# Channel normalisation and two residual attention layers over image batches

A Trainium2 kernel in raw Bass, and a series of changes to it. Each change is traced through the code, then its result is given.

The kernel takes eight batch elements of 256 channels by 1024 pixels through two attention layers. For each one, `xn` is loaded, centred on a mean product, squared on the scalar engine, and multiplied by `rstd`, which lives in `o[:, 1, :]`; the tensor engine then projects `xn` to queries, keys and values. Each of two head groups runs a row phase, which finds the minima of the negated scores and the sums of exponentials, and a column phase, which forms the probabilities. The `SIDES` tables place the second layer of the previous batch and the normalisation of the next batch between these tiles. Every engine has its own queue, and `need` waits on semaphores that count a fixed credit per batch.

## The inputs

The reference program's inputs, by name, type and shape:

~~~text
x: float32 [8, 256, 32, 32]
L0_conv_gamma: float32 [1, 256, 1, 1]
L0_conv_w_qkv: float32 [768, 256]
L0_conv_w_out: float32 [256, 256]
L0_conv_cpb_w0: float32 [64, 2]
L0_conv_cpb_b0: float32 [64]
L0_conv_cpb_w1: float32 [64, 64]
L0_conv_cpb_b1: float32 [64]
L0_conv_cpb_w2: float32 [8, 64]
L0_conv_cpb_b2: float32 [8]
L1_conv_Wf: float32 [32, 256]
L1_conv_bf: float32 [32]
L1_conv_Wg: float32 [32, 256]
L1_conv_bg: float32 [32]
L1_conv_Wh: float32 [256, 256]
L1_conv_bh: float32 [256]
L1_conv_gamma: float32 [1]
~~~

## The kernel

This version passes the check below. Parts that the changes do not touch are left out, as marked.

~~~python
from contextlib import ExitStack
import numpy as np
import concourse.bass as bass
from concourse import mybir
ALU = mybir.AluOpType
ACT = mybir.ActivationFunctionType
AX_X = mybir.AxisListType.X
F32 = mybir.dt.float32
F32R = mybir.dt.float32r
P = 128
HD = 32
HG = P // HD
EPS = 1e-5
LEAK = 0.1
BIG = 3.0e38
BIASED = 3
HP = HG // 2
P_SLOTS = 5
PV_LAG = 2
def two_layer_attention(nc, x, mlp_in, rel_in, wqkv_in, gamma_in, ident_in, wout_in, wh_in, wfg_in, bfg_in,
                        bh, gamma1, out):
    B, C, H, W = x.shape
    N = H * W
    KC = C // P
    NT = N // P
    HALF = 512
    NHALF = N // HALF
    G = C // P
    ROWS = P // W
    DY, DX = 2 * H - 1, 2 * W - 1
    NA = H + (NT - 1) * ROWS
    D0 = mlp_in.shape[0] // 2
    SCALE = HD ** -0.5
    KS = 3 * HD
    TG = NHALF * NT
    x_dram = x.rearrange("b (k p) h w -> b p k (h w)", p=P)
    out_dram = out.rearrange("b (k p) h w -> b p k (h w)", p=P)
    table_dram = nc.dram_tensor("bias_table", [G * HG, DY * DX], F32)
    q_dram = nc.dram_tensor("q_parts", [2, HG, HD, N], F32)
    k_dram = nc.dram_tensor("k_parts", [2, HG, HD, N], F32)
    lines_dram = nc.dram_tensor("bias_lines", [G, W, HG, DY, W], F32)
    with ExitStack() as ctx:
        def sb(name, shape, dt=F32):
            return ctx.enter_context(nc.sbuf_tensor(name, shape, dt))
        def sem(name):
            return ctx.enter_context(nc.semaphore(name))
        psum = ctx.enter_context(nc.psum_tensor("psum", [P, 8, HALF], F32))
        def pair(bank):
            return psum[:, bank:bank + 2, :].rearrange("p a b -> p (a b)")
# ... lines 50 to 60 left out
        bias_lines = sb("bias_lines_sb", [P, G * HG, NA * W])
        xn = sb("xn", [P, KC, N])
        st = sb("st", [P, 2, N], F32R)
        q_stack = sb("q_stack", [KS + 2, G, NHALF, HG, HALF], F32R)
        k_stack = sb("k_stack", [KS + 2, G, HG, N], F32R)
        vT = sb("vT", [P, NT, C])
        nmax = sb("nmax", [P, HG * NT])
        rowsum = sb("rowsum", [P, HG * NT])
        lnsum = sb("lnsum", [P, HG * NT])
        invsum = sb("invsum", [P, HG * NT])
        shift = sb("shift", [P, HG * NT])
        shift_hi = sb("shift_hi", [P, HG * NT], F32R)
        shift_parts = sb("shift_parts", [P, NHALF, 2, HG * NT // NHALF])
        shift_rows = sb("shift_rows", [HG * NT, NHALF, P], F32R)
        biased = sb("biased", [P, BIASED, N])
        probs = sb("probs", [P, P_SLOTS, 2, HALF])
        o = sb("o", [P, G, N])
        x1 = sb("x1", [P, KC, N])
        fg_stack = sb("fg_stack", [KS, 2, N], F32R)
        nmax1 = sb("nmax1", [P, NT])
        l1 = sb("l1", [P, NT])
        rl1 = sb("rl1", [P, NT])
        squares = st[:].bitcast(F32)
        lnvar = o[:, 1, :]
        rstd = o[:, 1, :]
        attn1 = (probs[:, 0].rearrange("p h n -> p (h n)"), probs[:, 1].rearrange("p h n -> p (h n)"), o[:, 1, :])
        hT = probs[:, 2:4].rearrange("p s h n -> p (s h n)").rearrange("p (t c) -> p t c", c=C)
        HS = 4
        hs = probs[:, 4].rearrange("p h n -> p (h n)").rearrange("p (s c) -> p s c", c=C)
        HPT = G * HG
        MROWS = (DY + 1) // 2
        MSTEPS = 4
        MC = MROWS * DX // MSTEPS
        assert MC * MSTEPS == MROWS * DX and MC <= HALF and 2 * D0 == P
        rel_sb = x1[:].rearrange("p k n -> p (k n)")[0:4, 0:MROWS * DX]
        table_sb = probs[:, 0:2].rearrange("p s h n -> p (s h n)")[0:2 * HPT, 0:MROWS * DX]
        sum1 = biased[:, 0, 0:2 * MC].rearrange("p (s n) -> p s n", s=2)
        hidden1, sum2, hidden2 = (probs[:, 2 + i].rearrange("p h n -> p (h n)")[:, 0:2 * MC]
                                  .rearrange("p (s n) -> p s n", s=2) for i in range(3))
        mlp = o[:, 0, 0:mlp_in.shape[1]]
        w1T, w2T = mlp[:, 0:P], mlp[:, P:P + 2 * HPT]
        b1_col, b2_col = mlp[:, P + 2 * HPT:P + 2 * HPT + 1], mlp[0:2 * HPT, P + 2 * HPT + 1:P + 2 * HPT + 2]
        w0T = mlp[0:4, P + 2 * HPT + 3:2 * P + 2 * HPT + 3]
        b0_col = mlp[:, P + 2 * HPT + 2:P + 2 * HPT + 3]
        mlp_loaded = sem("mlp_loaded")
        ones_set = sem("ones_set")
        scaled_w = sem("scaled_w")
        weights_loaded = sem("weights_loaded")
# ... lines 109 to 116 left out
        credit = {}
        def counted(name, per_batch):
            s = sem(name)
            credit[name] = (s, per_batch)
            return s
        x_loaded = counted("x_loaded", 16)
        res_loaded = counted("res_loaded", 16)
        Q_DMAS = 3 * NHALF * 16
        K_DMAS = 3 * 16
        q_stored = counted("q_stored", G * 16)
        q_loaded = counted("q_loaded", G * Q_DMAS)
        k_stored = counted("k_stored", G * 16)
        k_loaded = counted("k_loaded", G * K_DMAS)
        rows_loaded = counted("rows_loaded", G * NHALF * 32)
        y_stored = counted("y_stored", 16)
        TENSOR = dict(mean_mm=1, var_mm=1, qk_mm=2 * (NHALF + 1), v_mm=NT, a_mm=G * HG * NT,
                      shift_mm=G * NHALF, s_mm=G * TG * HP,
                      pv_mm=G * TG, proj_mm=KC * NHALF, fg_mm=3, h_mm=NT, s1_mm=NT, sa_mm=NT)
        VECTOR = dict(centered=KC, normed=KC, lo_ready=2 * (NHALF + 1), a_max=G * HG * NT, scaled=G * NHALF,
                      shifted=2 * G * NHALF, split_hi=G * NHALF,
                      parts_ready=G * NHALF, bias_added=G * TG * HP, x1_ready=KC * NHALF, fg_lo=3, h_ready=NT,
                      nmax1_ready=NT, rl1_ready=NT, y_ready=KC * NHALF)
        SCALAR = dict(squared=KC, rstd_ready=2, hi_ready=2 * (NHALF + 1), v_ready=NT,
                      sum_ready=G * HG * NT, ln_ready=2 * G * NHALF,
                      rows_ready=G * NHALF, probs_ready=G * TG * HP, o_ready=G * NHALF, fg_hi=3, e1_ready=NT, hs_ready=NT)
        for kind in (TENSOR, VECTOR, SCALAR):
            for name, n in kind.items():
                counted(name, n)
        lines_loaded = [sem(f"lines_loaded_{h}") for h in range(G * HG)]
        per_batch = {name: k for name, (s, k) in credit.items()}
        SEMS = {name: s for name, (s, k) in credit.items()}
        def need(eng, name, b, n):
            value = b * per_batch[name] + n
            if value > 0:
                eng.wait_ge(SEMS[name], value)
        A_TILES = HG * NT
        HM = A_TILES // NHALF
        QUANTA = 4
        side_0 = [(3 + i, "q", i) for i in range(QUANTA)] + [(6, "high_q", 0), (8, "low_q", 0)]
        side_0 += [(4 + t, "v", t) for t in range(NT)] + [(3 + t, "keep_v", t) for t in range(NT)]
        side_0 += [(11 + i, "k", i) for i in range(QUANTA)] + [(14, "high_k", 0), (16, "low_k", 0)]
        side_0 += [(14 + i, "proj", i) for i in range(KC * NHALF * G)]
        side_0 += [(15 + 2 * j, "add_x", j) for j in range(KC * NHALF)]
        side_0 += [(20 + i, "mean", i) for i in range(QUANTA)] + [(23, "centre", 0), (24, "square", 0)]
        side_0 += [(24 + i, "f", i) for i in range(QUANTA)] + [(27, "high_f", 0), (29, "low_f", 0)]
        side_0 += [(27 + i, "var", i) for i in range(QUANTA)] + [(30, "rstd", 0)]
        side_1 = [(3 + t, "h", t) for t in range(NT)] + [(3 + t, "keep_h", t) for t in range(NT)]
        for t in range(NT):
            at = 6 + 8 * t // 3
            side_1 += [(at, "s1", t), (at, "max1", t), (at, "exp1", t), (at + 2, "invert", t), (at + 2, "scale_h", t)]
            side_1 += [(at + 4 + i, "sa", QUANTA * t + i) for i in range(QUANTA)]
        for side, at in ((side_0, HM), (side_1, HM + 2)):
            side += [(at, "ln", 0), (at + 2, "shift", 0), (at + 5, "turn", 0), (at + 4, "keep_rows", 0)]
        column_0 = [(1, "rstd", 1), (3, "norm", 0), (9, "norm", 1)]
        column_0 += [(4, "shift", 1), (6, "turn", 1), (6, "keep_rows", 1)]
        for kind, half, one, two in (("g", 0, 2, 4), ("g", 1, 8, 10), ("k0", 0, 14, 16), ("k0", 1, 24, 26)):
            column_0 += [(one, kind, 2 * half), (two, kind, 2 * half + 1), (two + 1, "high_" + kind, half),
                         (two + 3, "low_" + kind, half)]
        column_1 = [(i // 2, "add_y", i) for i in range(KC * NHALF)]
        column_1 += [(4, "shift", 1), (7, "turn", 1), (6, "keep_rows", 1)]
        for kind, half, one, two in (("q0", 0, 4, 6), ("q0", 1, 12, 14)):
            column_1 += [(one, kind, 2 * half), (two, kind, 2 * half + 1), (two + 1, "high_" + kind, half),
                         (two + 3, "low_" + kind, half)]
        SIDES = {(0, "rows"): side_0, (0, "columns"): column_0, (1, "rows"): side_1, (1, "columns"): column_1}
        LAYER_1 = ("proj", "add_x", "f", "high_f", "low_f", "g", "high_g", "low_g", "h", "keep_h", "s1", "max1",
                   "exp1", "invert", "scale_h", "sa", "add_y")
        AHEAD = ("mean", "centre", "square", "var", "rstd", "norm", "q0", "high_q0", "low_q0", "k0", "high_k0",
                 "low_k0")
        def side_work(g, phase, n, b, first, last):
            for at, kind, arg in SIDES[g, phase]:
                if at != n:
                    continue
                if kind in LAYER_1:
                    if not first:
                        yield kind, arg, b - 1
                elif kind in AHEAD:
                    if not last:
                        yield kind, arg, b + 1
                else:
                    yield kind, arg, b
        SN = TG * HP
        S_SLOTS = 3
# ... lines 199 to 211 left out
        def bank_of(g, first, item):
            items, banks = ring(g, first)
            return banks[items.index(item)]
        def before_in_bank(g, first, item):
            items, banks = ring(g, first)
            n = items.index(item)
            before = [i for i in range(n) if banks[i] == banks[n]]
            return items[before[-1]] if before else None
        def alone(kinds):
            for schedule in SIDES.values():
                for at, kind, arg in sorted(schedule, key=lambda entry: entry[0]):
                    if kind in kinds:
                        yield kind, arg, B - 1
        def batches(body):
            for b in range(B):
                body(b, first=(b == 0), last=(b == B - 1))
        def row_tile(m):
            r, rest = divmod(m, HM)
            h, t = divmod(rest, NT // NHALF)
            return r, h, r * (NT // NHALF) + t
        def column_tile(n):
            q, j = divmod(n, HP)
            half, t = divmod(q, NT)
            return half, t, j
        LEAD = 3
        def last_in_slot(n):
            return SN - (SN - 1 - n) % BIASED
        def split(g, t, half=NHALF - 1):
            return (1 - t) * NHALF + half + 1 if g == 0 else 2 * NHALF + t + 1
        def through_dram(eng, dram, store_sem):
            eng.dma_start(dram.ap().rearrange("l h d n -> (h d) l n"), st[:].bitcast(F32)).then_inc(store_sem, 16)
        def q_out(eng, b, g):
            need(eng, "lo_ready", b, split(g, 0))
            need(eng, "q_loaded", b, g * Q_DMAS)
            through_dram(eng, q_dram, q_stored)
        def q_in(eng, b, g, done):
            need(eng, "q_stored", b, 16 * (g + 1))
            need(eng, *done)
            for r, part in enumerate((0, 0, 1)):
                for half in range(NHALF):
                    eng.dma_start(q_stack[r * HD:(r + 1) * HD, g, half].bitcast(F32),
                                 q_dram.ap()[part, :, :, half * HALF:(half + 1) * HALF]
                                 .rearrange("h d n -> d h n")).then_inc(q_loaded, 16)
        def k_out(eng, b, g):
            need(eng, "lo_ready", b, split(g, 1))
            need(eng, "k_loaded", b, g * K_DMAS)
            through_dram(eng, k_dram, k_stored)
        def k_in(eng, b, g):
            need(eng, "k_stored", b, 16 * (g + 1))
            need(eng, "s_mm", b - 1, (g + 1) * SN)
            for r, part in enumerate((0, 1, 0)):
                eng.dma_start(k_stack[r * HD:(r + 1) * HD, g].bitcast(F32),
                             k_dram.ap()[part].rearrange("h d n -> d h n")).then_inc(k_loaded, 16)
        block = ctx.enter_context(nc.Block())
        @block.sync
        def _(sp):
            sp.dma_start(mlp, mlp_in).then_inc(mlp_loaded, 16)
            sp.dma_start(rel_sb, rel_in).then_inc(mlp_loaded, 16)
            sp.dma_start(xn[:], x_dram[0]).then_inc(x_loaded, 16)
            sp.dma_start(wqkvT[:], wqkv_in).then_inc(weights_loaded, 16)
            sp.dma_start(gamma_col[:], gamma_in).then_inc(weights_loaded, 16)
            def shift_to_stack(b, g, r):
                need(sp, "rows_ready", b, g * NHALF + r + 1)
                for part in range(2):
                    sp.dma_start(q_stack[KS + part:KS + part + 1, g, r].bitcast(F32)
                                 .rearrange("p h (t n) -> p (h t) n", n=P),
                                 shift_rows[part * HM:(part + 1) * HM, r, :].bitcast(F32)).then_inc(rows_loaded, 16)
            def residual_in(b):
                need(sp, "y_stored", b, 0)
                sp.dma_start(x1[:], x_dram[b]).then_inc(res_loaded, 16)
            def result_out(b):
                need(sp, "y_ready", b, KC * NHALF)
                sp.dma_start(out_dram[b], x1[:]).then_inc(y_stored, 16)
            def bias_in(g):
                for h in range(HG):
                    for yl in range(ROWS):
                        sp.dma_start(bias_lines[yl * W:(yl + 1) * W, g * HG + h],
                                     lines_dram.ap()[g, :, h, yl:yl + NA]
                                     .rearrange("x a w -> x (a w)")).then_inc(lines_loaded[g * HG + h], 16)
# ... lines 291 to 302 left out
            def element(b, first, last):
                q_out(sp, b, 1)
                q_in(sp, b, 1, ("s_mm", b, 0))
                if not last:
                    need(sp, "v_mm", b, NT)
                    need(sp, "qk_mm", b, split(1, 1))
                    sp.dma_start(xn[:], x_dram[b + 1]).then_inc(x_loaded, 16)
                k_out(sp, b, 1)
                k_in(sp, b, 1)
# ... lines 312 to 328 left out
        def _(pe):
            def product(quantum, bank, lhsT, src, done, rows=P):
                half, k = divmod(quantum, KC)
                mm = pe.matmul(psum[0:rows, bank + half, :], lhsT(k), src[:, k, half * HALF:(half + 1) * HALF],
                               start=(k == 0), stop=(k == KC - 1))
                if quantum == NHALF * KC - 1:
                    mm.then_inc(SEMS[done], 1)
            def do(kind, arg, b, g, first, last, tail=False):
                if kind == "mean":
                    if arg == 0:
                        need(pe, "x_loaded", b, 16)
                        need(pe, "lo_ready", b - 1, split(1, 1))
                    product(arg, 6, lambda k: mean_w[:], xn, "mean_mm")
                elif kind == "var":
                    if arg == 0:
                        need(pe, "squared", b, KC)
                    product(arg, 6, lambda k: mean_w[:], squares, "var_mm")
                elif kind in ("q", "k"):
                    t = ("q", "k").index(kind)
                    if arg == 0:
                        need(pe, "normed", b, KC)
                        if t == 0:
                            need(pe, "bias_added", b, 0)
                        else:
                            need(pe, "lo_ready", b, split(1, 0))
                    product(arg, 6, lambda k: wqkvT[:, k, t * C + P:t * C + 2 * P], xn, "qk_mm")
                elif kind in ("q0", "k0"):
                    t = ("q0", "k0").index(kind)
                    half, k = divmod(arg, KC)
                    bank = 5 - t * half
                    if k == 0:
                        need(pe, "normed", b, KC)
                        if t == 0 and half:
                            need(pe, "lo_ready", b, split(0, 0, 0))
                        elif t == 0:
                            need(pe, "lo_ready", b, split(0, 1, 0))
                            need(pe, "y_ready", b - 2, KC * NHALF)
                            need(pe, "o_ready", b - 1, NHALF)
                        elif half:
                            need(pe, "o_ready", b - 1, 1)
                        else:
                            need(pe, "fg_lo", b - 2, 3)
                            need(pe, "v_ready", b - 1, NT)
                    mm = pe.matmul(psum[:, bank, :], wqkvT[:, k, t * C:t * C + P],
                                   xn[:, k, half * HALF:(half + 1) * HALF], start=(k == 0), stop=(k == KC - 1))
                    if k == KC - 1:
                        mm.then_inc(SEMS["qk_mm"], 1)
                elif kind == "v":
# ... lines 377 to 380 left out
                    for k in range(KC):
                        mm = pe.matmul(psum[:, 4 + arg % 2, 0:C], xn[:, k, arg * P:(arg + 1) * P],
                                       wqkvT[:, k, 2 * C:3 * C], start=(k == 0), stop=(k == KC - 1))
                    mm.then_inc(SEMS["v_mm"], 1)
# ... lines 385 to 477 left out
            def beside(g, phase, n, b, first, last):
                for kind, arg, e in side_work(g, phase, n, b, first, last):
                    if kind == "turn":
                        bank = free_bank((kind, arg), b, g, first, last)
                        need(pe, "parts_ready", b, g * NHALF + arg + 1)
                        pe.matmul(psum[0:2 * HM, bank, 0:P], shift_parts[:, arg].rearrange("p l m -> p (l m)"),
                                  ident[:], start=True, stop=True).then_inc(SEMS["shift_mm"], 1)
                    else:
                        do(kind, arg, e, g, first, last)
            def row_tiles(b, g, first, m):
                if m == 0:
                    need(pe, "q_loaded", b, (g + 1) * Q_DMAS)
                    need(pe, "k_loaded", b, (g + 1) * K_DMAS)
                r, h, t = row_tile(m)
                bank = free_bank(("rows", m), b, g, first, False)
                lhsT = q_stack[0:KS, g, t * P // HALF, h, t * P % HALF:t * P % HALF + P]
                keys = k_stack[0:KS, g, h, :]
                pe.matmul(psum[:, bank, :], lhsT, keys[:, 0:HALF], start=True, stop=True)
                pe.matmul(psum[:, bank + 1, :], lhsT, keys[:, HALF:N], start=True,
                          stop=True).then_inc(SEMS["a_mm"], 1)
            def rows_phase(b, g, first, last):
                for m in range(A_TILES):
                    if m >= LEAD:
                        row_tiles(b, g, first, m)
                    beside(g, "rows", m, b, first, last)
# ... lines 503 to 543 left out
            for step in range(MSTEPS + 2):
                m = step
                if m < MSTEPS:
                    if m >= 2:
                        pe.wait_ge(hidden1_sum, m - 1)
                    pe.matmul(psum[:, m % 2, 0:MC], w0T, rel_sb[:, m * MC:(m + 1) * MC], start=True,
                              stop=True).then_inc(hidden1_mm, 1)
                m = step - 1
                if 0 <= m < MSTEPS:
# ... lines 553 to 555 left out
                    pe.matmul(psum[:, 2 + m % 2, 0:MC], w1T, hidden1[:, m % 2], start=True,
                              stop=True).then_inc(hidden2_mm, 1)
                m = step - 2
                if m >= 0:
# ... lines 560 to 562 left out
                    pe.matmul(psum[0:2 * HPT, 4 + m % 2, 0:MC], w2T, hidden2[:, m % 2], start=True,
                              stop=True).then_inc(table_mm, 1)
                for at, kind in ((1, "mean"), (4, "var")):
                    if step == at:
# ... lines 567 to 575 left out
            pe.wait_ge(consts_loaded, 16 * N_CONSTS)
            pe.wait_ge(ones_set, 1)
            for m in range(LEAD):
                row_tiles(0, 0, True, m)
            def element(b, first, last):
                for g in range(G):
                    rows_phase(b, g, first, last)
                    columns_phase(b, g, first, last)
# ... lines 584 to 587 left out
        def _(act):
# ... lines 589 to 596 left out
            assert n == N_CONSTS
            def do(kind, arg, b, g, first, last, tail=False):
                if kind == "square":
                    need(act, "k_stored", b - 1, 16 * G)
                    for k in range(KC):
                        need(act, "centered", b, k + 1)
                        nc.scalar.activation(squares[:, k, :], xn[:, k, :], ACT.Square).then_inc(SEMS["squared"], 1)
                elif kind == "rstd":
                    if arg == 1:
                        need(act, "rstd_ready", b, 1)
                        nc.scalar.activation(rstd, lnvar, ACT.Exp, scale=-0.5).then_inc(SEMS["rstd_ready"], 1)
                        return
                    need(act, "var_mm", b, 1)
                    need(act, "proj_mm", b - 2, KC * NHALF)
                    nc.scalar.activation(lnvar, pair(6), ACT.Ln, bias=eps_col[:, 0:1]).then_inc(SEMS["rstd_ready"], 1)
                elif kind == "high_q":
                    need(act, "qk_mm", b, split(1, 0))
# ... lines 614 to 628 left out
                elif kind == "keep_v":
                    if arg == 0:
                        need(act, "pv_mm", b, 0)
                    need(act, "v_mm", b, arg + 1)
                    nc.scalar.copy(vT[:, arg, :], psum[:, 4 + arg % 2, 0:C]).then_inc(SEMS["v_ready"], 1)
                elif kind == "high_f":
                    need(act, "fg_mm", b, 1)
# ... lines 636 to 670 left out
            def output(b, g, half, last):
                if g == 0:
                    need(act, "proj_mm", b - 1, KC * NHALF)
                else:
                    need(act, "sa_mm", b - 1, NT)
                    if not last:
                        need(act, "normed", b + 1, KC)
                need(act, "pv_mm", b, g * TG + (half + 1) * NT)
                nc.scalar.copy(back(o[:, g, :], half * HALF, HALF, N), psum[:, 4 + half, :]).then_inc(SEMS["o_ready"], 1)
            act.wait_ge(mlp_loaded, 32)
            for step in range(MSTEPS + 1):
# ... lines 682 to 695 left out
                if step == 2:
                    do("square", 0, 0, 1, True, False)
            do("rstd", 0, 0, 1, True, False)
            do("rstd", 1, 0, 1, True, False)
            for kind, arg in (("high_k0", 0), ("high_k0", 1), ("high_q0", 0), ("high_q0", 1)):
                do(kind, arg, 0, 1, True, False)
                if (kind, arg) == ("high_k0", 1):
                    k_out(nc.scalar, 0, 0)
# ... lines 704 to 707 left out
            def element(b, first, last):
                for g in range(G):
                    for m in range(A_TILES):
                        need(act, "a_max", b, g * A_TILES + m + 1)
                        nc.scalar.activation(biased[:, m % BIASED, :], biased[:, m % BIASED, :], ACT.Exp, scale=-1.0,
                                             bias=nmax[:, m:m + 1],
# ... lines 714 to 716 left out
                        elif m == 2 and not first:
                            output(b - 1, 1, 1, False)
                        for kind, arg, e in side_work(g, "rows", m, b, first, last):
                            do(kind, arg, e, g, first, last)
                    do("ln", 1, b, g, first, last)
                    for n in range(SN):
                        need(act, "bias_added", b, g * SN + n + 1)
                        if n >= P_SLOTS:
                            need(act, "pv_mm", b, g * TG + (n - P_SLOTS) // HP + 1)
                        elif n == 0:
                            need(act, "pv_mm", b, g * TG)
                            need(act, "sa_mm", b - 2 + g, NT)
                        nc.scalar.activation(probs[:, n % P_SLOTS], biased[:, n % BIASED, :]
                                             .rearrange("p (i n) -> p i n", i=2),
                                             ACT.Exp).then_inc(SEMS["probs_ready"], 1)
                        if n == SN // NHALF + (PV_LAG + 1) * HP - 1:
                            output(b, g, 0, last)
                        for kind, arg, e in side_work(g, "columns", n, b, first, last):
                            do(kind, arg, e, g, first, last)
                if last:
                    output(b, 1, 1, last)
            batches(element)
            for kind, arg, b in alone(LAYER_1):
                do(kind, arg, b, 1, False, False, tail=True)
        @block.gpsimd
        def _(pool):
            nc.gpsimd.memset(k_stack[KS:KS + 2].bitcast(F32), 1.0).then_inc(ones_set, 1)
        @block.vector
        def _(dve):
            nc.vector.memset(mean_w[:], 1.0 / C)
            nc.vector.memset(eps_col[:], EPS).then_inc(consts_set, 1)
            def do(kind, arg, b, g, first, last, tail=False):
                if kind == "centre":
                    need(dve, "mean_mm", b, 1)
                    for k in range(KC):
                        nc.vector.tensor_tensor(xn[:, k, :], xn[:, k, :], pair(6),
                                                ALU.subtract).then_inc(SEMS["centered"], 1)
                elif kind == "norm":
                    if arg == 0:
                        need(dve, "rstd_ready", b, 2)
                        need(dve, "centered", b, KC)
                    nc.vector.tensor_tensor(xn[:, arg, :], xn[:, arg, :], rstd, ALU.mult).then_inc(SEMS["normed"], 1)
                elif kind == "low_q":
                    need(dve, "hi_ready", b, split(1, 0))
                    nc.vector.scalar_tensor_tensor(st[:, 1, ::-1], pair(6), SCALE, st[:, 0, ::-1].bitcast(F32),
                                                   ALU.mult, ALU.subtract).then_inc(SEMS["lo_ready"], 1)
                elif kind == "low_k":
                    need(dve, "hi_ready", b, split(1, 1))
                    nc.vector.tensor_tensor(st[:, 1, :], pair(6), st[:, 0, :].bitcast(F32),
                                            ALU.subtract).then_inc(SEMS["lo_ready"], 1)
                elif kind == "low_q0":
                    need(dve, "hi_ready", b, split(0, 0, arg))
                    nc.vector.scalar_tensor_tensor(back(st[:, 1, :], arg * HALF, HALF, N), psum[:, 5, :], SCALE,
                                                   back(st[:, 0, :], arg * HALF, HALF, N).bitcast(F32),
                                                   ALU.mult, ALU.subtract).then_inc(SEMS["lo_ready"], 1)
                elif kind == "low_k0":
                    cols = slice(arg * HALF, (arg + 1) * HALF)
                    need(dve, "hi_ready", b, split(0, 1, arg))
                    nc.vector.tensor_tensor(st[:, 1, cols], psum[:, 5 - arg, :], st[:, 0, cols].bitcast(F32),
                                            ALU.subtract).then_inc(SEMS["lo_ready"], 1)
                elif kind == "add_x":
                    c, half = divmod(arg, NHALF)
# ... lines 779 to 781 left out
                    need(dve, "proj_mm", b, arg + 1)
                    nc.vector.tensor_tensor(x1[:, c, cols], x1[:, c, cols], psum[:, 4 + arg % 2, :],
                                            ALU.add).then_inc(SEMS["x1_ready"], 1)
                elif kind in ("low_f", "low_g"):
# ... lines 786 to 789 left out
                    need(dve, "fg_hi", b, t + arg + 1)
                    nc.vector.scalar_tensor_tensor(fg_stack[rows, t, cols], src, bfg[rows, t:t + 1],
                                                   fg_stack[rows, t, cols].bitcast(F32), ALU.add,
                                                   ALU.subtract).then_inc(SEMS["fg_lo"], 1)
                elif kind == "shift":
                    u = g * NHALF + arg
                    cols = slice(arg * HM, (arg + 1) * HM)
                    need(dve, "a_max", b, g * A_TILES + (arg + 1) * HM)
                    need(dve, "ln_ready", b, 2 * u + 2)
                    need(dve, "shift_mm", b, u - 1)
                    nc.vector.tensor_tensor(invsum[:, cols], rowsum[:, cols], invsum[:, cols],
                                            ALU.mult).then_inc(SEMS["scaled"], 1)
                    need(dve, "scaled", b, u + 1)
                    nc.vector.scalar_tensor_tensor(lnsum[:, cols], invsum[:, cols], -1.0, lnsum[:, cols],
                                                   ALU.add, ALU.add).then_inc(SEMS["shifted"], 1)
                    need(dve, "shifted", b, 2 * u + 1)
                    nc.vector.tensor_tensor(shift[:, cols], nmax[:, cols], lnsum[:, cols],
                                            ALU.subtract).then_inc(SEMS["shifted"], 1)
                    need(dve, "shifted", b, 2 * u + 2)
                    nc.vector.tensor_copy(shift_hi[:, cols], shift[:, cols]).then_inc(SEMS["split_hi"], 1)
                    need(dve, "split_hi", b, u + 1)
                    nc.vector.tensor_copy(shift_parts[:, arg, 0], shift_hi[:, cols].bitcast(F32))
# ... lines 812 to 819 left out
                elif kind == "max1":
# ... lines 821 to 823 left out
                    elif arg == 2 and not tail and not last:
                        need(dve, "normed", b + 2, KC)
                    elif arg >= 3:
                        need(dve, "sa_mm", b, arg - 2)
                    need(dve, "s1_mm", b, arg + 1)
                    nc.vector.tensor_scalar(attn1[arg % 3], pair(bank), -1.0, BIG, ALU.mult, ALU.min,
                                            accum_out=nmax1[:, arg:arg + 1]).then_inc(SEMS["nmax1_ready"], 1)
                elif kind == "invert":
                    need(dve, "e1_ready", b, arg + 1)
                    nc.vector.reciprocal(rl1[:, arg:arg + 1], l1[:, arg:arg + 1]).then_inc(SEMS["rl1_ready"], 1)
                elif kind == "add_y":
                    if arg == 0:
# ... lines 836 to 838 left out
                    cols = slice(half * HALF, (half + 1) * HALF)
                    nc.vector.scalar_tensor_tensor(x1[:, c, cols], psum[:, 4 + 2 * c + half, :],
                                                   gamma1_col[:, 0:1], x1[:, c, cols], ALU.mult,
                                                   ALU.add).then_inc(SEMS["y_ready"], 1)
            for step in range(MSTEPS + 2):
                m = step
                if m < MSTEPS:
                    dve.wait_ge(hidden1_sum, m + 1)
                    if m >= 2:
                        dve.wait_ge(hidden2_mm, m - 1)
                    nc.vector.scalar_tensor_tensor(hidden1[:, m % 2], sum1[:, m % 2], LEAK, sum1[:, m % 2],
                                                   ALU.mult, ALU.max).then_inc(hidden1_ready, 1)
                m = step - 1
                if 0 <= m < MSTEPS:
                    dve.wait_ge(hidden2_sum, m + 1)
                    if m >= 2:
                        dve.wait_ge(table_mm, m - 1)
                    nc.vector.scalar_tensor_tensor(hidden2[:, m % 2], sum2[:, m % 2], LEAK, sum2[:, m % 2],
                                                   ALU.mult, ALU.max).then_inc(hidden2_ready, 1)
                m = step - 2
                if m >= 0:
                    dve.wait_ge(table_mm, m + 1)
                    nc.vector.tensor_scalar(table_sb[:, m * MC:(m + 1) * MC], psum[0:2 * HPT, 4 + m % 2, 0:MC],
                                            b2_col, None, ALU.add).then_inc(table_ready, 1)
                if step == 0:
                    dve.wait_ge(mlp_loaded, 32)
                if step == 1:
                    dve.wait_ge(weights_loaded, 32)
                    for k in range(KC):
                        nc.vector.tensor_scalar(wqkvT[:, k, :], wqkvT[:, k, :], gamma_col[:, k:k + 1], None,
                                                ALU.mult).then_inc(scaled_w, 1)
                    do("centre", 0, 0, 1, True, False)
            for k in range(KC):
                do("norm", k, 0, 1, True, False)
            dve.wait_ge(consts_loaded, 16 * N_CONSTS)
            for kind, arg in (("low_k0", 0), ("low_k0", 1), ("low_q0", 0), ("low_q0", 1)):
                do(kind, arg, 0, 1, True, False)
            def element(b, first, last):
                for g in range(G):
                    for m in range(A_TILES):
                        r, h, t = row_tile(m)
                        a0 = ROWS * t * W
                        free = (("sum_ready", b, g * A_TILES + m - BIASED + 1) if m >= BIASED else
                                ("probs_ready", b, (g - 1) * SN + last_in_slot(m)))
                        if first:
                            dve.wait_ge(lines_loaded[g * HG + h], 16 * ROWS)
                        need(dve, *free)
                        need(dve, "a_mm", b, g * A_TILES + m + 1)
                        nc.vector.tensor_tensor_reduce(biased[:, m % BIASED, :], pair(bank_of(g, first, ("rows", m))),
                                                       bias_lines[:, g * HG + h, a0:a0 + N], -1.0, BIG, ALU.add,
                                                       ALU.min, nmax[:, m:m + 1]).then_inc(SEMS["a_max"], 1)
                        for kind, arg, e in side_work(g, "rows", m, b, first, last):
                            do(kind, arg, e, g, first, last)
                    for n in range(SN):
                        half, t, j = column_tile(n)
# ... lines 894 to 899 left out
                        bank = bank_of(g, first, ("columns", n))
                        nc.vector.tensor_tensor(biased[:, n % BIASED, :].rearrange("p (i n) -> p i n", i=2),
                                                psum[:, bank:bank + 2, :],
                                                bias_lines[:, g * HG + 2 * j:g * HG + 2 * j + 2, a0:a0 + HALF],
                                                ALU.add).then_inc(SEMS["bias_added"], 1)
                        for kind, arg, e in side_work(g, "columns", n, b, first, last):
                            do(kind, arg, e, g, first, last)
            batches(element)
            for kind, arg, b in alone(LAYER_1):
                do(kind, arg, b, 1, False, False, tail=True)
N_CONSTS = 7
KS_PARTS = 3
def back(ap, start, count, total):
    first = total - 1 - start
    stop = first - count
    return ap[:, first:(stop if stop >= 0 else None):-1]
_INS = ["x", "L0_conv_gamma", "L0_conv_w_qkv", "L0_conv_w_out", "L0_conv_cpb_w0", "L0_conv_cpb_b0",
        "L0_conv_cpb_w1", "L0_conv_cpb_b1", "L0_conv_cpb_w2", "L0_conv_cpb_b2", "L1_conv_Wf", "L1_conv_bf",
        "L1_conv_Wg", "L1_conv_bg", "L1_conv_Wh", "L1_conv_bh", "L1_conv_gamma"]
_OUTS = [((8, 256, 32, 32), "float32")]
def relative_grid(side):
    d = np.arange(side - 1, -side, -1, dtype=np.float32)
    line = (np.sign(d) * np.log(np.abs(d) + np.float32(1.0))).astype(np.float32)
    dy, dx = np.meshgrid(line, line, indexing="ij")
    rows = side
    parts = [a[half * (side - 1):half * (side - 1) + rows].ravel() for half in range(2) for a in (dy, dx)]
    return np.stack(parts)
def by_partition(w):
    t = np.ascontiguousarray(w.T)
    return t.reshape(t.shape[0] // P, P, t.shape[1]).transpose(1, 0, 2)
def twice(w):
    rows, cols = w.shape
    both = np.zeros((2 * rows, 2 * cols), np.float32)
    both[:rows, :cols] = w
    both[rows:, cols:] = w
    return both
# ... lines 936 to 954 left out
def kernel(**inputs):
# ... lines 956 to 961 left out
    for name, a in named:
        arrays[f"in_{name}_dram"] = a
        args.append(nc.dram_tensor(f"in_{name}_dram", a.shape, mybir.dt.from_np(a.dtype), kind="ExternalInput").ap())
    for i, (shape, dtype) in enumerate(_OUTS):
        args.append(nc.dram_tensor(f"out_{i}_dram", shape, mybir.dt.from_np(np.dtype(dtype)),
# ... lines 967 to 971 left out
~~~

## The check

Each version is built for the chip and then run in the instruction-level simulator with its race detector on. The run must end, and the outputs must be finite and agree with the reference within bounds. A version can fail by a data race (a PSUM bank conflict among them), a semaphore race, a deadlock, NaN or inf, wrong values, a read of memory that it has not written, or a refusal by the build. The simulator fills memory that was never written with NaN and refuses most reads of bytes that still belong to an earlier tile.

## Change 1, to the kernel above

~~~diff
--- before.py
+++ after.py
@@ -132,14 +132,15 @@
         TENSOR = dict(mean_mm=1, var_mm=1, qk_mm=2 * (NHALF + 1), v_mm=NT, a_mm=G * HG * NT,
                       shift_mm=G * NHALF, s_mm=G * TG * HP,
                       pv_mm=G * TG, proj_mm=KC * NHALF, fg_mm=3, h_mm=NT, s1_mm=NT, sa_mm=NT)
-        VECTOR = dict(centered=KC, normed=KC, lo_ready=2 * (NHALF + 1), a_max=G * HG * NT, scaled=G * NHALF,
+        POOL = dict(normed=KC)
+        VECTOR = dict(centered=KC, lo_ready=2 * (NHALF + 1), a_max=G * HG * NT, scaled=G * NHALF,
                       shifted=2 * G * NHALF, split_hi=G * NHALF,
                       parts_ready=G * NHALF, bias_added=G * TG * HP, x1_ready=KC * NHALF, fg_lo=3, h_ready=NT,
                       nmax1_ready=NT, rl1_ready=NT, y_ready=KC * NHALF)
         SCALAR = dict(squared=KC, rstd_ready=2, hi_ready=2 * (NHALF + 1), v_ready=NT,
                       sum_ready=G * HG * NT, ln_ready=2 * G * NHALF,
                       rows_ready=G * NHALF, probs_ready=G * TG * HP, o_ready=G * NHALF, fg_hi=3, e1_ready=NT, hs_ready=NT)
-        for kind in (TENSOR, VECTOR, SCALAR):
+        for kind in (TENSOR, VECTOR, SCALAR, POOL):
             for name, n in kind.items():
                 counted(name, n)
         lines_loaded = [sem(f"lines_loaded_{h}") for h in range(G * HG)]
@@ -167,7 +168,7 @@
             side_1 += [(at + 4 + i, "sa", QUANTA * t + i) for i in range(QUANTA)]
         for side, at in ((side_0, HM), (side_1, HM + 2)):
             side += [(at, "ln", 0), (at + 2, "shift", 0), (at + 5, "turn", 0), (at + 4, "keep_rows", 0)]
-        column_0 = [(1, "rstd", 1), (3, "norm", 0), (9, "norm", 1)]
+        column_0 = [(1, "rstd", 1)]
         column_0 += [(4, "shift", 1), (6, "turn", 1), (6, "keep_rows", 1)]
         for kind, half, one, two in (("g", 0, 2, 4), ("g", 1, 8, 10), ("k0", 0, 14, 16), ("k0", 1, 24, 26)):
             column_0 += [(one, kind, 2 * half), (two, kind, 2 * half + 1), (two + 1, "high_" + kind, half),
@@ -741,6 +742,14 @@
         @block.gpsimd
         def _(pool):
             nc.gpsimd.memset(k_stack[KS:KS + 2].bitcast(F32), 1.0).then_inc(ones_set, 1)
+            pool.wait_ge(ones_set, 1)
+            def normalise(b, k):
+                need(pool, "centered", b, KC)
+                need(pool, "rstd_ready", b, 2)
+                nc.gpsimd.tensor_tensor(xn[:, k, :], xn[:, k, :], rstd, ALU.mult).then_inc(SEMS["normed"], 1)
+            for b in range(B):
+                for k in range(KC):
+                    normalise(b, k)
         @block.vector
         def _(dve):
             nc.vector.memset(mean_w[:], 1.0 / C)
@@ -751,11 +760,6 @@
                     for k in range(KC):
                         nc.vector.tensor_tensor(xn[:, k, :], xn[:, k, :], pair(6),
                                                 ALU.subtract).then_inc(SEMS["centered"], 1)
-                elif kind == "norm":
-                    if arg == 0:
-                        need(dve, "rstd_ready", b, 2)
-                        need(dve, "centered", b, KC)
-                    nc.vector.tensor_tensor(xn[:, arg, :], xn[:, arg, :], rstd, ALU.mult).then_inc(SEMS["normed"], 1)
                 elif kind == "low_q":
                     need(dve, "hi_ready", b, split(1, 0))
                     nc.vector.scalar_tensor_tensor(st[:, 1, ::-1], pair(6), SCALE, st[:, 0, ::-1].bitcast(F32),
~~~

The multiplication of `xn` by `rstd` moves from the vector engine to a new GpSimd loop `normalise`, and its `column_0` entries and vector branch are removed while the opening `do("norm", ...)` calls stay. Two things are to be checked: whether `normed` rises by exactly `KC` per batch, and whether every later writer of `xn` and of `o[:, 1, :]` is ordered after the GpSimd reads and writes.

`POOL = dict(normed=KC)` gives `normed` a credit of 2, and `normalise` runs once for each `b` and `k`, each `tensor_tensor` adding 1. With the branch gone, the two opening `do("norm", ...)` calls match nothing in the vector `do` and emit nothing, and `column_0` yields none. Each batch adds exactly 2, and `2 * b + 2` means that both halves are written.

GpSimd waits for `centered` and for `rstd_ready` at 2; the latter follows `var_mm` and so `squared`, after the scalar reads of `xn`. The next load of `xn` has `need(sp, "qk_mm", b, split(1, 1))`, all 6 products, and these wait for `normed`. Centring and the next `lnvar` write follow that load through `mean_mm`, `squared` and `var_mm`.

Of the other writers of `o[:, 1, :]`, two wait directly: `output` on `need(act, "normed", b + 1, KC)` and `max1`, at `arg == 2`, on `need(dve, "normed", b + 2, KC)`; `exp1` follows `max1` through `nmax1_ready`. In the last batch, its own row tiles already follow `normed` through the products. `pool.wait_ge(ones_set, 1)` finishes the memset before the loop starts.

Verdict: it passes the check.

Result: the version passed the check.

## Change 2, on top of change 1

This one passes the check and is taken as given; a later change starts from it.

~~~diff
--- before.py
+++ after.py
@@ -760,6 +760,11 @@
                     for k in range(KC):
                         nc.vector.tensor_tensor(xn[:, k, :], xn[:, k, :], pair(6),
                                                 ALU.subtract).then_inc(SEMS["centered"], 1)
+                elif kind == "norm":
+                    if arg == 0:
+                        need(dve, "rstd_ready", b, 2)
+                        need(dve, "centered", b, KC)
+                    nc.vector.tensor_tensor(xn[:, arg, :], xn[:, arg, :], rstd, ALU.mult).then_inc(SEMS["normed"], 1)
                 elif kind == "low_q":
                     need(dve, "hi_ready", b, split(1, 0))
                     nc.vector.scalar_tensor_tensor(st[:, 1, ::-1], pair(6), SCALE, st[:, 0, ::-1].bitcast(F32),
@@ -872,8 +877,6 @@
                         nc.vector.tensor_scalar(wqkvT[:, k, :], wqkvT[:, k, :], gamma_col[:, k:k + 1], None,
                                                 ALU.mult).then_inc(scaled_w, 1)
                     do("centre", 0, 0, 1, True, False)
-            for k in range(KC):
-                do("norm", k, 0, 1, True, False)
             dve.wait_ge(consts_loaded, 16 * N_CONSTS)
             for kind, arg in (("low_k0", 0), ("low_k0", 1), ("low_q0", 0), ("low_q0", 1)):
                 do(kind, arg, 0, 1, True, False)
~~~

## Change 3, on top of change 2

~~~diff
--- before.py
+++ after.py
@@ -168,7 +168,7 @@
             side_1 += [(at + 4 + i, "sa", QUANTA * t + i) for i in range(QUANTA)]
         for side, at in ((side_0, HM), (side_1, HM + 2)):
             side += [(at, "ln", 0), (at + 2, "shift", 0), (at + 5, "turn", 0), (at + 4, "keep_rows", 0)]
-        column_0 = [(1, "rstd", 1)]
+        column_0 = [(1, "rstd", 1), (3, "norm", 0), (9, "norm", 1)]
         column_0 += [(4, "shift", 1), (6, "turn", 1), (6, "keep_rows", 1)]
         for kind, half, one, two in (("g", 0, 2, 4), ("g", 1, 8, 10), ("k0", 0, 14, 16), ("k0", 1, 24, 26)):
             column_0 += [(one, kind, 2 * half), (two, kind, 2 * half + 1), (two + 1, "high_" + kind, half),
~~~

The entries `(3, "norm", 0)` and `(9, "norm", 1)` are put into `column_0`, beside the GpSimd loop `normalise` and the vector `"norm"` branch. Two things are to be checked: whether each half of `xn` is multiplied by `rstd` exactly once per batch with all accesses ordered, and whether a wait on `normed` for `KC` implies that both halves of that batch are complete.

`side_work` yields `"norm"` for `b + 1`, as the kind is in `AHEAD`. In batch 0 the vector engine therefore multiplies `xn[:, 0, :]` for batch 1 at column 3 and `xn[:, 1, :]` at column 9. GpSimd runs `normalise(1, 0)` and `normalise(1, 1)` on the same bytes. Both engines are released by the same two values, `rstd_ready` at 4 and `centered` at 4, and each works in place.

The waits on `normed` for batch 1 all stand later: `"k0"` at column 14, `"q0"` in `column_1`, `output` in group 1, and `"q"` and `"k"` in batch 1. No engine can therefore carry GpSimd's completion to the vector engine by column 3. The vector read of `xn[:, 0, :]` is unordered against the GpSimd write of that half, which is a data race.

The count is a second fault: batch 1 adds 4 to `normed` against a credit of 2, so the value 4 can be reached with half 1 unfinished, and `rstd` is applied twice. It is met later, because the first product that waits for that value stands at column 14.

Verdict: it fails with a data race.

Result: the version failed with a data race.

~~~text
RaceCondition: Single-core race (core 0)
READ(xn) without proper synchronization with prior op WRITE(xn) which is Pool instruction #9, but this READ is only synchronized with Pool instructions through #8.
Prior Instruction I-10285 :  PL TensorTensor wait:S[rstd_ready]>=4 out=[dt.float32@xn_set:[[2048, 128], [1, 1024]]] in=[dt.float32@xn_set:[[2048, 128], [1, 1024]], dt.float32@o_set+1024:[[2048, 128], [1, 1024]]] op=AluOpType.mult  update:S[normed]++1
Current Instruction I-10531 : DVE TensorTensor wait:S[centered]>=4 out=[dt.float32@xn_set:[[2048, 128], [1, 1024]]] in=[dt.float32@xn_set:[[2048, 128], [1, 1024]], dt.float32@o_set+1024:[[2048, 128], [1, 1024]]] op=AluOpType.mult  update:S[normed]++1
~~~

## Change 4, to the kernel above

~~~diff
--- before.py
+++ after.py
@@ -741,6 +741,14 @@
         @block.gpsimd
         def _(pool):
             nc.gpsimd.memset(k_stack[KS:KS + 2].bitcast(F32), 1.0).then_inc(ones_set, 1)
+            pool.wait_ge(ones_set, 1)
+            def normalise(b, k):
+                need(pool, "centered", b, KC)
+                need(pool, "rstd_ready", b, 2)
+                nc.gpsimd.tensor_tensor(xn[:, k, :], xn[:, k, :], rstd, ALU.mult).then_inc(SEMS["normed"], 1)
+            for b in range(B):
+                for k in range(KC):
+                    normalise(b, k)
         @block.vector
         def _(dve):
             nc.vector.memset(mean_w[:], 1.0 / C)
~~~

A GpSimd loop `normalise` is added that multiplies both halves of `xn` by `rstd` for every batch and increments `normed`, while the vector engine's `"norm"` work stays. Two things are to be checked: whether each half of `xn` is scaled exactly once per batch with its accesses ordered across engines, and whether the increments of `normed` agree with its credit of `KC` per batch.

The vector opening still calls `do("norm", k, 0, 1, True, False)` for `k` of 0 and 1, and GpSimd begins with `normalise(0, 0)` and `normalise(0, 1)`. For half 0 both engines wait for exactly `rstd_ready` at 2 and `centered` at 2, and both read and write `xn[:, 0, :]` in place. The scalar engine's second `"rstd"` call releases them together.

The vector branch waits on nothing that GpSimd raises, and both its conditions come from before the multiplication. Its read of `xn[:, 0, :]` in the opening is therefore unordered against the GpSimd write of the same half: a data race in the first batch. Run one after the other, the two would scale the half by `rstd` twice.

`VECTOR` keeps `normed=KC`, a credit of 2, while each batch now adds 4, two from each engine. The value 2 that `need(pe, "normed", b, KC)` awaits in batch 0 can be two increments for half 0, and batch 1's value of 4 is reached by batch 0 alone. This second fault is met later, since it needs a product that waits on `normed`, and `rstd_ready` releases both engines' multiplications before any such product can start.

Verdict: it fails with a data race.

Result: the version failed with a data race.

~~~text
RaceCondition: Single-core race (core 0)
READ(xn) without proper synchronization with prior op WRITE(xn) which is Pool instruction #7, but this READ is only synchronized with Pool instructions through #4.
Prior Instruction I-10279 :  PL TensorTensor wait:S[rstd_ready]>=2 out=[dt.float32@xn_set:[[2048, 128], [1, 1024]]] in=[dt.float32@xn_set:[[2048, 128], [1, 1024]], dt.float32@o_set+1024:[[2048, 128], [1, 1024]]] op=AluOpType.mult  update:S[normed]++1
Current Instruction I-10366 : DVE TensorTensor wait:S[centered]>=2 out=[dt.float32@xn_set:[[2048, 128], [1, 1024]]] in=[dt.float32@xn_set:[[2048, 128], [1, 1024]], dt.float32@o_set+1024:[[2048, 128], [1, 1024]]] op=AluOpType.mult  update:S[normed]++1
~~~
